# Reordering the tile turns, their fetches and the second weight load in the first projection pass of layer C, on the tensor and scalar engines

A Trainium2 kernel in raw Bass, reviewed for correctness before it was run.

## The reference

~~~python
import numpy as np
import jax
import jax.numpy as jnp
def _softmax(x, axis=-1):
    return jax.nn.softmax(x, axis=axis)
def _gelu(x):
    return jax.nn.gelu(x, approximate=True)
def _silu(x):
    return jax.nn.silu(x)
def _sigmoid(x):
    return jax.nn.sigmoid(x)
def _layernorm(x, axis=-1, eps=1e-05):
    m = jnp.mean(x, axis=axis, keepdims=True)
    v = jnp.var(x, axis=axis, keepdims=True)
    return (x - m) / jnp.sqrt(v + eps)
def _scatter_add(tgt, idx, src, axis=0):
    return tgt.at[idx].add(src)
def _segment_sum(src, seg, n):
    return jax.ops.segment_sum(src, seg, n)
kernel_name = 'mk_gnn_resnorm_d2_gnn_r8_26290f'
def setup_inputs(seed: int=0):
    np.random.seed(seed)
    _w = jnp.asarray
    def _rec_inputs():
        import jax
        import jax.numpy as jnp
        _gk = jax.random.key(seed)
        x = -0.0001126 + 1 * jax.random.normal(jax.random.fold_in(_gk, 1), (1250, 768), jnp.float32)
        src = jax.random.randint(jax.random.fold_in(_gk, 2), (40000,), 0, 1250, jnp.int32)
        dst = jax.random.randint(jax.random.fold_in(_gk, 3), (40000,), 0, 1250, jnp.int32)
        _o = jnp.argsort(dst, stable=True)
        src = src[_o]
        dst = dst[_o]
        edge_type_3 = jax.random.randint(jax.random.fold_in(_gk, 12), (40000,), 0, 3, jnp.int32)
        return (x, src, dst, edge_type_3)
    x, src, dst, edge_type_3 = _rec_inputs()
    def _L0_gnn_setup():
        import jax, jax.numpy as jnp
        import numpy as np
        N = 1250
        E = 20000
        D = 768
        H1, C1 = (4, 192)
        H2, C2 = (2, 96)
        EPS = 1e-05
        NEG_SLOPE = 0.2
        def layer_norm(x, g, b):
            mu = x.mean(-1, keepdims=True)
            var = ((x - mu) ** 2).mean(-1, keepdims=True)
            return (x - mu) * jax.lax.rsqrt(var + EPS) * g + b
        def gat_conv(x, src, dst, W, a_src, a_dst, bias, H, C, n):
            h = (x @ W).reshape(n, H, C)
            s_src = (h * a_src).sum(-1)
            s_dst = (h * a_dst).sum(-1)
            e = jax.nn.leaky_relu(s_src[src] + s_dst[dst], NEG_SLOPE)
            emax = jax.ops.segment_max(e, dst, num_segments=n)
            ee = jnp.exp(e - emax[dst])
            denom = jax.ops.segment_sum(ee, dst, num_segments=n)
            alpha = ee / denom[dst]
            out = jax.ops.segment_sum(alpha[:, :, None] * h[src], dst, num_segments=n)
            return out.reshape(n, H * C) + bias
        key = jax.random.key(seed)
        ks = jax.random.split(key, 16)
        sd = 1.0 / np.sqrt(D)
        inp = {'x': jax.random.normal(ks[0], (N, D), jnp.float32), 'edge_index': jax.random.randint(ks[1], (2, E), 0, N, jnp.int64), 'norm_g': jnp.ones((D,), jnp.float32), 'norm_b': jnp.zeros((D,), jnp.float32), 'W1': jax.random.normal(ks[2], (D, H1 * C1), jnp.float32) * sd, 'a_src1': jax.random.normal(ks[3], (H1, C1), jnp.float32) * sd, 'a_dst1': jax.random.normal(ks[4], (H1, C1), jnp.float32) * sd, 'b1': jnp.zeros((H1 * C1,), jnp.float32), 'W2': jax.random.normal(ks[5], (H1 * C1, H2 * C2), jnp.float32) * sd, 'a_src2': jax.random.normal(ks[6], (H2, C2), jnp.float32) * sd, 'a_dst2': jax.random.normal(ks[7], (H2, C2), jnp.float32) * sd, 'b2': jnp.zeros((H2 * C2,), jnp.float32), 'Wu': jax.random.normal(ks[8], (D + H2 * C2, D), jnp.float32) / np.sqrt(D + H2 * C2), 'bu': jnp.zeros((D,), jnp.float32)}
        return inp
    _L0_gnn_all = _L0_gnn_setup()
    _L0_gnn_in = {k: v for k, v in _L0_gnn_all.items() if k in ('norm_g', 'norm_b', 'W1', 'a_src1', 'a_dst1', 'b1', 'W2', 'a_src2', 'a_dst2', 'b2', 'Wu', 'bu')}
    del _L0_gnn_all
    def _L1_gnn_setup():
        import jax, jax.numpy as jnp
        import numpy as np
        NEG_SLOPE = 0.2
        EPS = 1e-16
        N_NODES = 4096
        N_EDGES = 20000
        DIM = 768
        HEADS1 = 4
        OUT1 = DIM // HEADS1
        HEADS2 = 1
        OUT2 = DIM
        N_REL = 3
        def rgat_conv(x, W, q, k, b, src, dst, etype, heads, out_ch, n_nodes):
            xr = jnp.einsum('nd,rdf->rnf', x, W)
            oi = xr[etype, dst]
            oj = xr[etype, src]
            qi = oi @ q
            kj = oj @ k
            alpha = jax.nn.leaky_relu(qi + kj, NEG_SLOPE)
            m = jax.ops.segment_max(alpha, dst, num_segments=n_nodes)
            e = jnp.exp(alpha - m[dst])
            z = jax.ops.segment_sum(e, dst, num_segments=n_nodes)
            a = e / (z[dst] + EPS)
            msg = (a[:, :, None] * oj.reshape(-1, heads, out_ch)).reshape(-1, heads * out_ch)
            out = jax.ops.segment_sum(msg, dst, num_segments=n_nodes)
            return out + b
        key = jax.random.key(seed)
        ks = jax.random.split(key, 12)
        s = 0.02
        return {'x': jax.random.normal(ks[0], (N_NODES, DIM), dtype=jnp.float32), 'edge_index': jax.random.randint(ks[1], (2, N_EDGES), 0, N_NODES, dtype=jnp.int64), 'edge_type': jax.random.randint(ks[2], (N_EDGES,), 0, N_REL, dtype=jnp.int64), 'W1': jax.random.normal(ks[3], (N_REL, DIM, HEADS1 * OUT1), dtype=jnp.float32) * s, 'q1': jax.random.normal(ks[4], (HEADS1 * OUT1, HEADS1), dtype=jnp.float32) * s, 'k1': jax.random.normal(ks[5], (HEADS1 * OUT1, HEADS1), dtype=jnp.float32) * s, 'b1': jnp.zeros((HEADS1 * OUT1,), dtype=jnp.float32), 'W2': jax.random.normal(ks[6], (N_REL, DIM, HEADS2 * OUT2), dtype=jnp.float32) * s, 'q2': jax.random.normal(ks[7], (HEADS2 * OUT2, HEADS2), dtype=jnp.float32) * s, 'k2': jax.random.normal(ks[8], (HEADS2 * OUT2, HEADS2), dtype=jnp.float32) * s, 'b2': jnp.zeros((HEADS2 * OUT2,), dtype=jnp.float32)}
    _L1_gnn_all = _L1_gnn_setup()
    _L1_gnn_in = {k: v for k, v in _L1_gnn_all.items() if k in ('W1', 'q1', 'k1', 'b1', 'W2', 'q2', 'k2', 'b2')}
    del _L1_gnn_all
    return {'x': x, 'src': src, 'dst': dst, 'edge_type_3': edge_type_3, 'L0_gnn_norm_g': _L0_gnn_in['norm_g'], 'L0_gnn_norm_b': _L0_gnn_in['norm_b'], 'L0_gnn_W1': _L0_gnn_in['W1'], 'L0_gnn_a_src1': _L0_gnn_in['a_src1'], 'L0_gnn_a_dst1': _L0_gnn_in['a_dst1'], 'L0_gnn_b1': _L0_gnn_in['b1'], 'L0_gnn_W2': _L0_gnn_in['W2'], 'L0_gnn_a_src2': _L0_gnn_in['a_src2'], 'L0_gnn_a_dst2': _L0_gnn_in['a_dst2'], 'L0_gnn_b2': _L0_gnn_in['b2'], 'L0_gnn_Wu': _L0_gnn_in['Wu'], 'L0_gnn_bu': _L0_gnn_in['bu'], 'L1_gnn_W1': _L1_gnn_in['W1'], 'L1_gnn_q1': _L1_gnn_in['q1'], 'L1_gnn_k1': _L1_gnn_in['k1'], 'L1_gnn_b1': _L1_gnn_in['b1'], 'L1_gnn_W2': _L1_gnn_in['W2'], 'L1_gnn_q2': _L1_gnn_in['q2'], 'L1_gnn_k2': _L1_gnn_in['k2'], 'L1_gnn_b2': _L1_gnn_in['b2']}
def reference(x, src, dst, edge_type_3, L0_gnn_norm_g, L0_gnn_norm_b, L0_gnn_W1, L0_gnn_a_src1, L0_gnn_a_dst1, L0_gnn_b1, L0_gnn_W2, L0_gnn_a_src2, L0_gnn_a_dst2, L0_gnn_b2, L0_gnn_Wu, L0_gnn_bu, L1_gnn_W1, L1_gnn_q1, L1_gnn_k1, L1_gnn_b1, L1_gnn_W2, L1_gnn_q2, L1_gnn_k2, L1_gnn_b2):
    import jax
    import jax.numpy as jnp
    def _L0_gnn_ref(x, edge_index, norm_g, norm_b, W1, a_src1, a_dst1, b1, W2, a_src2, a_dst2, b2, Wu, bu):
        import jax, jax.numpy as jnp
        import numpy as np
        N = 1250
        E = 20000
        D = 768
        H1, C1 = (4, 192)
        H2, C2 = (2, 96)
        EPS = 1e-05
        NEG_SLOPE = 0.2
        def layer_norm(x, g, b):
            mu = x.mean(-1, keepdims=True)
            var = ((x - mu) ** 2).mean(-1, keepdims=True)
            return (x - mu) * jax.lax.rsqrt(var + EPS) * g + b
        def gat_conv(x, src, dst, W, a_src, a_dst, bias, H, C, n):
            h = (x @ W).reshape(n, H, C)
            s_src = (h * a_src).sum(-1)
            s_dst = (h * a_dst).sum(-1)
            e = jax.nn.leaky_relu(s_src[src] + s_dst[dst], NEG_SLOPE)
            emax = jax.ops.segment_max(e, dst, num_segments=n)
            ee = jnp.exp(e - emax[dst])
            denom = jax.ops.segment_sum(ee, dst, num_segments=n)
            alpha = ee / denom[dst]
            out = jax.ops.segment_sum(alpha[:, :, None] * h[src], dst, num_segments=n)
            return out.reshape(n, H * C) + bias
        loops = jnp.arange(N, dtype=edge_index.dtype)
        src = jnp.concatenate([edge_index[0], loops])
        dst = jnp.concatenate([edge_index[1], loops])
        x_norm = layer_norm(x, norm_g, norm_b)
        out1 = gat_conv(x_norm, src, dst, W1, a_src1, a_dst1, b1, H1, C1, N)
        out2 = gat_conv(out1, src, dst, W2, a_src2, a_dst2, b2, H2, C2, N)
        combined = jnp.concatenate([x, out2], axis=-1)
        return combined @ Wu + bu
    def _L1_gnn_ref(x, edge_index, edge_type, W1, q1, k1, b1, W2, q2, k2, b2):
        import jax, jax.numpy as jnp
        import numpy as np
        NEG_SLOPE = 0.2
        EPS = 1e-16
        N_NODES = 4096
        N_EDGES = 20000
        DIM = 768
        HEADS1 = 4
        OUT1 = DIM // HEADS1
        HEADS2 = 1
        OUT2 = DIM
        N_REL = 3
        def rgat_conv(x, W, q, k, b, src, dst, etype, heads, out_ch, n_nodes):
            xr = jnp.einsum('nd,rdf->rnf', x, W)
            oi = xr[etype, dst]
            oj = xr[etype, src]
            qi = oi @ q
            kj = oj @ k
            alpha = jax.nn.leaky_relu(qi + kj, NEG_SLOPE)
            m = jax.ops.segment_max(alpha, dst, num_segments=n_nodes)
            e = jnp.exp(alpha - m[dst])
            z = jax.ops.segment_sum(e, dst, num_segments=n_nodes)
            a = e / (z[dst] + EPS)
            msg = (a[:, :, None] * oj.reshape(-1, heads, out_ch)).reshape(-1, heads * out_ch)
            out = jax.ops.segment_sum(msg, dst, num_segments=n_nodes)
            return out + b
        src, dst = (edge_index[0], edge_index[1])
        n = x.shape[0]
        h = rgat_conv(x, W1, q1, k1, b1, src, dst, edge_type, HEADS1, OUT1, n)
        h = jax.nn.elu(h)
        out = rgat_conv(h, W2, q2, k2, b2, src, dst, edge_type, HEADS2, OUT2, n)
        return out
    edge_index = jnp.stack([src, dst])
    x = _layernorm(x + _L0_gnn_ref(x, edge_index, L0_gnn_norm_g, L0_gnn_norm_b, L0_gnn_W1, L0_gnn_a_src1, L0_gnn_a_dst1, L0_gnn_b1, L0_gnn_W2, L0_gnn_a_src2, L0_gnn_a_dst2, L0_gnn_b2, L0_gnn_Wu, L0_gnn_bu), axis=-1)
    x = _layernorm(x + _L1_gnn_ref(x, edge_index, edge_type_3, L1_gnn_W1, L1_gnn_q1, L1_gnn_k1, L1_gnn_b1, L1_gnn_W2, L1_gnn_q2, L1_gnn_k2, L1_gnn_b2), axis=-1)
    return x
_drawn_inputs = setup_inputs
def setup_inputs(seed=0):
    import zlib
    import numpy as np
    out = dict(_drawn_inputs(seed))
    spreads = {'L0_gnn_norm_g': (1.0, 0.6),
     'L0_gnn_norm_b': (0.0, 0.1),
     'L0_gnn_b1': (0.0, 0.1),
     'L0_gnn_b2': (0.0, 0.1),
     'L0_gnn_bu': (0.0, 0.1),
     'L1_gnn_b1': (0.0, 0.1),
     'L1_gnn_b2': (0.0, 0.1)}
    factors = {'L0_gnn_a_src1': 5.578,
     'L0_gnn_a_dst1': 8.0,
     'L0_gnn_a_src2': 8.0,
     'L0_gnn_a_dst2': 8.0,
     'L1_gnn_W1': 3.914,
     'L1_gnn_q1': 8.0,
     'L1_gnn_k1': 8.0,
     'L1_gnn_q2': 8.0,
     'L1_gnn_k2': 8.0}
    for name, (base, spread) in spreads.items():
        noise = np.random.default_rng([zlib.crc32(name.encode()), seed]).standard_normal(out[name].shape)
        drawn = base * np.exp(spread * noise) if base else spread * noise
        out[name] = jnp.asarray(drawn.astype(out[name].dtype))
    for name, factor in factors.items():
        out[name] = (out[name] * factor).astype(out[name].dtype)
    return out
~~~

## The kernel before

This version passed the check below.

Parts that the change does not touch are left out, as marked.

~~~python
from contextlib import ExitStack, contextmanager
import numpy as np
import concourse.bass as bass
from concourse import mybir
F32 = mybir.dt.float32
F16 = mybir.dt.float16
BF16 = mybir.dt.bfloat16
I32 = mybir.dt.int32
U16 = mybir.dt.uint16
ALU = mybir.AluOpType
ACT = mybir.ActivationFunctionType
AX = mybir.AxisListType
P = 128
N = 1250
D = 768
T = (N + P - 1) // P
NP = T * P
LAST = N - (T - 1) * P
DT = D // P
NE = 40000
EC = 125
NCH = NE // EC
W = 16
W_SHIFT = 4
NW = NP // W
WROW = T * 3 * W
WKEY = 512
SRC_SHIFT = 7
TAB_C0 = 96
RELS = 3
TOTAL = RELS
BIG = 1.0e30
EPS_LN = 1e-5
EPS_Z = 1e-16
WCH = 6
OH = 3
SLOW = 2
ALO = 4
ALL_LO = range(17, 27)
BANKS = 4
BANKS_USED = 3
M_UNITS = 16
M_WINDOWS, G_WINDOWS, STATS_WINDOWS = (1, 18), (22, 76), (4, 18)
SQRT_AFTER, RECIPROCAL_AFTER, CENTRE_FROM, CENTRES = 18, 22, 19, 2
TOTAL_AFTER = [max(8 * (t + 1) + 5, 33 + 2 * t) for t in range(T)]
MASK_RING, MASKS_OUT, TOTALS, LAG = 3, 5, 5, 3
S_ROWS_AT, S_LOAD_AT = 12, 15
PAIR_AT = {"a": (5, 6, 8, 11), "c": (1, 2, 4, 7)}
SEARCHES_LATE = [(2, 2), (4, 3)]
PQ_GROUP_C, PQ_MASK_C, EXP_GROUP_C = 42, 46, 57
# ... lines 51 to 72 left out
HA = H2 + 1 + 4
A = Conv("a", [TOTAL], 4, HA, 2 * HA, 0, 4, 1, False, 0)
A_COLS = [2 * HA + 2 * A.RH, 2 * HA]
B = Conv("b", [TOTAL], 2, H2W, 0, 8, 2, 1, False, 0)
C = Conv("c", [0, 1, 2], 4, 192, 384, 8, 4, 1, True, 1)
DD = Conv("d", [0, 1, 2], 1, 768, 0, 32, 1, 1, True, 0)
CONVS = [A, B, C, DD]
PQ_UP = [1, 3, 4, 6]
MAX_A = [th for step in range(T + LAG) for th in [*((step, h) for h in range(2) if step < T),
                                                  *((step - LAG, h) for h in range(2, 4) if step >= LAG)]]
MAX_A_AT = {th: i + 1 for i, th in enumerate(MAX_A)}
VCOLS = 38
RHS = HA + 2
U_GROUPS = 2 * T
U_EARLY, U_PQ, U_BEFORE = 1, 10, 15
U_AFTER_STEP = {i: (U_BEFORE + n // 2, n % 2) for n, i in enumerate([1, 2, 5, 6, 9, 10, 13, 14, 16, 17])}
XE_B = 3
B2_AFTER = [5, 7]
U_RING = 3
TH, FH = T // 2, D // 2
STEPS_D = RELS * TH
PAIRS_D = [(r, p) for r in range(RELS) for p in range(TH)]
PRODUCTS = "P1 P2 P6 P7 P5 P3 P4".split()
A_SLOTS, H_SLOTS, H_PITCH = 4, 4, 386
SPARE = 3
BLOCKS = 4
QH, QE = FH // 2, FH // 2 + 6
UNITS = [(r, h) for r in range(RELS) for h in range(2)]
ROUNDS = len(UNITS) * TH
TILES_D = [t + half * TH for t in range(TH) for half in range(2)]
SAVE_ORDER = [*range(T - 4, T), *range(T - 4)]
LAST_BEFORE_UP = 4
LAST_SAVE_ORDER = [0, 5, 2, 3, 4, 6, 7, 8, 9, 1]
ORDER_D = [(q + late, name) for q in range(ROUNDS + 1)
           for late, name in ((0, "P1"), (-1, "P7"), (0, "P2"), (-1, "P4"), (0, "P5"), (-1, "P3"), (0, "P6"))
           if 0 <= q + late < ROUNDS]
DONE_D = {key: i + 1 for i, key in enumerate(ORDER_D)}
S_ROUND, MAX_ROUND, PQ_ROUND = 6, 8, 25
FIRST_STEP_D = 27
SAVE_AT = 1
OUT_AT = 9
RING = 5
MAXG = NW * NCH
STEP_CREDIT = 30
SAVE_AFTER = 2
Y_FIRST = 3
SHARED = 4
def gnn_program(nc, t_in, out):
    with ExitStack() as ctx:
        def sb(name, shape, dt):
            return ctx.enter_context(nc.sbuf_tensor(name, shape, dt))
        def sem(name):
            return ctx.enter_context(nc.semaphore(name))
        def dram(name, shape, dt):
            return nc.dram_tensor(name, shape, dt, kind="Internal").ap()
# ... lines 128 to 160 left out
        ps = ctx.enter_context(nc.psum_tensor("ps", [P, 8 * 512], F32))
# ... lines 162 to 168 left out
        XT_END = DT * NP
# ... lines 170 to 180 left out
        WG_END = WG1_AT + DT * A_COLS[1]
# ... lines 182 to 220 left out
        WTH = DT * (D // 2)
        wt_half = [carve(work, i % 3 * WTH, WTH).rearrange("p (f d) -> p f d", f=DT) for i in range(12)]
        WT_HALVES = [(c, r, h) for c in (C, DD) for r in range(RELS) for h in range(2)]
# ... lines 224 to 231 left out
        MASKS = [(TOTAL, 0)] + [m for t in range(T) for m in [*[(TOTAL, t + 1)] * (t + 1 < T), *((r, t) for r in range(RELS))]]
# ... lines 233 to 248 left out
        RAW = 4 * 3 * QE
# ... lines 250 to 319 left out
        BASE_FIRST = [t for t in range(T) if (t + 1) * D <= 2560 or t * D >= 2560 + T * H2C]
        BASE_LAST = [t for t in range(T) if t not in BASE_FIRST]
        BASE_SETS = [BASE_FIRST[0:1], BASE_FIRST[1:3], BASE_LAST, BASE_FIRST[3:]]
        base_set = lambda t: [t in b for b in BASE_SETS].index(True)
        sbc_c = [v.rearrange("p (h n) -> p h n", h=2) for v in (flat_f[TOTAL][:, 0:2 * NP], carve(feat, 0, 2 * NP))]
        SETS_C = [(p, r) for p in range(2) for r in range(RELS)]
# ... lines 326 to 414 left out
        y_mm_used = sem("y_mm_used")
        y_in, y_mm = [sem(f"y_in{i}") for i in range(len(BASE_SETS))], sem("y_mm")
        n_std, n_sqrt, y_done = sem("n_std"), sem("n_sqrt"), sem("y_done")
        y_out = sem("y_out")
# ... lines 419 to 440 left out
        TB = 2
# ... lines 442 to 750 left out
        def _(pe):
# ... lines 752 to 966 left out
            def project_d(ci, s):
                def turn(e):
                    pe.wait_ge(elu_done, e + 1)
                    if e:
# ... lines 971 to 1012 left out
                        if p == 0:
                            pe.wait_ge(d_w, 4 * u + 3)
                    elif name == "P4":
                        at, left, right, start = x_bank, xT[:, 3:6, high], t4, False
                        pe.wait_ge(d_c, q + 1)
                        if p == 0:
                            pe.wait_ge(d_w, 4 * u + 4)
                    else:
                        at, left, right, start = z_bank, xs[2][:, :, low], b22, False
                        pe.wait_ge(d_c22, q + 1)
                    n_ = QE if ext else QH
                    for j in range(3):
                        last = mm(bank(at, n_), left[:, j, :], right[:, j, 0:n_], start=(start and j == 0), stop=(j == 2),
                                  skip_group_check=True)
                    last.then_inc(d_prod, 1)
                def turn_rows(ready, count, columns, number, turned_rows, part):
                    if part:
                        pe.wait_ge(d_rows, 1 if ready is sd_done else 2)
                    else:
                        pe.wait_ge(ready, count)
                    for t in range(8) if part == 0 else range(8, T):
                        o = 6 * 512 + t % 8 * P
                        last = nc.tensor.transpose(ps[0:number, o:o + P], columns[:, t, 0:number], identf[:, :])
                    last.then_inc(turned_rows, 1)
                turn(0)
                turn(1)
                pe.wait_ge(*sems[C].saved.at(6 * T))
                for q, name in ORDER_D:
                    product(q, name)
                    for part, after in enumerate(("P1", "P4")):
                        round_ = q + part
                        if name == after and round_ < TH - 1 and (part == 0 or round_):
                            turn(2 * round_ + 2 + part)
                        if name == after and round_ == S_ROUND:
                            turn_rows(sd_done, ci, sd, RELS, srow_t, part)
                        if name == after and round_ == PQ_ROUND:
                            turn_rows(pq_ready, PQ_UP[ci], pq, 2 * RELS, pq_t, part)
                    if (q, name) == (0, "P2"):
                        turn(3)
            def layer(ci, c, ph):
                s = sems[c]
                def turn(t):
                    pe.wait_ge(y_done, t + 1)
                    if t:
                        pe.wait_ge(*s.xt_done.at(t))
                    for j in range(DT):
                        at = 2 * 512 + j * P
                        last = nc.tensor.transpose(ps[:, at:at + P], featv[:, t, j * P:(j + 1) * P], identf[:, :])
                    last.then_inc(s.turned.sem, 1)
                def second_layer(t):
                    if t:
                        pe.wait_ge(y_mm_used, t)
                    for h in range(2):
                        for q in range(2):
                            last = mm(bank(4 + h * 2 + q, 384 + q), o2T[h][0:K2, t * P:(t + 1) * P],
                                      wub[0:K2, h, q * 384:(q + 1) * 384 + q], start=True, stop=True)
                    last.then_inc(y_mm, 1)
                def turn_rows(ready, count, columns, number, turned_rows):
                    pe.wait_ge(ready, count)
                    at = rows_bank(c) * 512
                    for t in range(T):
                        last = nc.tensor.transpose(ps[0:number, at + t * P:at + (t + 1) * P],
                                                   columns[:, t, 0:number], identf[:, :])
                    last.then_inc(turned_rows, 1)
                if c is B:
                    turn_rows(sd_done, ci, sd, c.RH, srow_t)
                    for g in range(U_EARLY, U_BEFORE):
                        if g == U_PQ:
                            turn_rows(pq_ready, PQ_UP[ci], pq, 2 * c.RH, pq_t)
                        u_group(g)
                        if g in B2_AFTER:
                            bias_product(B2_AFTER.index(g))
                    b_attention(s)
                    pe.wait_ge(o2_copied, 1)
                    keep_clock(24, 2 * 512)
                    end_phase(pe, ph)
                    return
                def project(n):
                    i, t = n // T, n % T
                    if t == 0:
                        pe.wait_ge(*s.w_in[i % 2].at(16 * (i // 2 + 1)))
                    if n == 0:
                        pe.wait_ge(v_in, ci - 1)
                    if i == 0:
                        pe.wait_ge(*s.xt_done.at(t + 1))
                        if n >= 2:
                            pe.wait_ge(*s.proj_ev.at(n - 1))
                    else:
                        pe.wait_ge(*s.proj_ev.at(n - 3))
                    cols = c.columns(i)
                    wv = wring[i % 2][:, 0:DT * cols].rearrange("p (j c) -> p j c", j=DT)
                    for j in range(DT):
                        last = mm(bank(n % 4 if i else n % 2, cols), xT[:, j, t * P:(t + 1) * P], wv[:, j, :],
                                  start=(j == 0), stop=(j == DT - 1))
                    last.then_inc(s.proj_mm.sem, 1)
                if c is C:
                    second_layer(0)
                    keep_clock(24, 512)
                    second_layer(1)
                    keep_clock(24, 512)
                    turn(0)
                    keep_clock(16, 512)
                    for t in range(T):
                        if t + 2 < T:
                            second_layer(t + 2)
                        project(t)
                        if t + 1 < T:
                            turn(t + 1)
                if c is DD:
                    project_d(ci, s)
                elif c is not A:
                    for n in range(T, len(c.pieces) * T):
                        if n == c.s_rows_at:
                            turn_rows(sd_done, ci, sd, c.RH, srow_t)
                        if n == PQ_GROUP_C:
                            pe.wait_ge(pq_ready, PQ_UP[ci])
                            turn_pair(c, 0)
                        project(n)
                    end_phase(pe, ph)
                if c is not DD:
                    pe.wait_ge(ones, 1 if c is A else ci)
                    body = c.unroll * c.R
                    hx = hx_a if c is A else hx_c
                    with trips(pe, c) as it:
                        for i in range(body * T):
                            m, k = i // T, i % T
                            u, r = m // c.R, m % c.R
                            n = it * (body * T) + i
                            if i == PAIR_AT[c.name][1]:
                                pe.wait_ge(pq_ready, PQ_UP[ci] + 1)
                                turn_pair(c, 1)
                            if i == c.R * T:
                                pe.wait_ge(pq_c, PQ_UP[ci] + 1)
                            pe.wait_ge(*s.p_ready.at(n + 1))
                            pe.wait_ge(*s.hx_in[i % RING].at(it * (16 * body * T // RING) + 16 * (i // RING + 1)))
                            for t in range(T):
                                if r == 0 and k == 0 and t % TB == 0:
                                    ahead = t - (T - SHARED) + TB if t >= T - SHARED else 0
                                    pe.wait_ge(*s.saved.at((it * c.unroll + u) * T + (T + ahead)))
                                last = mm(sums_at(c, t, u), xe_of(c)[i % RING][:, t * P:(t + 1) * P],
                                          hx[:, i % RING, 0:1 + c.width],
                                          start=(r == 0 and k == 0 and t % TB == 0), stop=(r == c.R - 1 and k == T - 1),
                                          skip_group_check=True)
                            last.then_inc(s.p_used.sem, 1)
                else:
                    for g in range(TH):
                        for m in range(STEPS_D):
                            n = g * STEPS_D + m
                            pe.wait_ge(d_ready, n + 1)
                            a = a_slot[n % A_SLOTS]
                            if n == 0:
                                pe.wait_ge(d_c21, ROUNDS)
                                pe.wait_ge(d_c12, ROUNDS)
                            if n == 1:
                                pe.wait_ge(ones, ci)
                            for i, name in enumerate(PRODUCTS):
                                if g and m == 0:
                                    if i == 0 and g >= 2:
                                        pe.wait_ge(d_sums, 6 * (g - 1))
                                    if i == 1:
                                        pe.wait_ge(d_p1, g)
                                    if i >= 2:
                                        pe.wait_ge(d_sums, 6 * (g - 1) + i - 1)
                                at, block_, width = {
                                    "P1": (0, 0, FH + 1), "P2": (2, 1, FH + 1), "P5": (4, 2, FH + 1), "P3": (7, 3, FH),
                                    "P7": (6, 4, FH), "P6": (5, 5, FH), "P4": (3, 6, FH)}[name]
                                last = mm(bank(product_bank(g, i), width), a[:, at * P:(at + 1) * P], h_block(n, block_, width),
                                          start=(m == 0), stop=(m == STEPS_D - 1), skip_group_check=True)
                                if m == STEPS_D - 1 and i < 6:
                                    last.then_inc(d_mm, 1)
                            last.then_inc(d_used, 1)
            layer(0, A, 0)
            pe.wait_ge(u_diag, 1)
            pe.wait_ge(*sems[A].saved.at(5 * T))
            for g in range(U_EARLY):
                u_group(g)
            end_phase(pe, 1)
            layer(1, B, 2)
            layer(2, C, 3)
            layer(3, DD, 5)
        @block.scalar
        def _(act):
            act.wait_ge(e_in, 16 * 3)
            act.dma_start(wt_a.rearrange("p (f d) -> p f d", f=8), t_in["wt_a"].rearrange("(f p) d -> p f d", p=96)).then_inc(wt_a_in, 16)
            s = sems[A]
            def m_unit(i):
                if i == 0:
                    act.wait_ge(rhs_in, 16)
                    act.wait_ge(vb_done, 1)
                    vb = bank(7, 32)[0:96, :].rearrange("p (f h q) -> p f h q", f=8, h=2)
                    for q in range(2):
                        last = nc.scalar.activation(rhs[:, :, H2 + 1 + 2 * q:H2 + 3 + 2 * q], vb[:, :, :, q], ACT.Copy)
                    last.then_inc(rhs_ready, 1)
                elif i <= 2 * DT:
                    j, p = (i - 1) // 2, (i - 1) % 2
                    act.wait_ge(m_done, i)
                    o = bank(3 + p, 2 * RHS).rearrange("p (h c) -> p h c", h=2)
                    nc.scalar.activation(wg[p][:, j, 0:2 * HA].rearrange("p (h c) -> p h c", h=2), o[:, :, 0:HA], ACT.Copy)
                    nc.scalar.activation(wg[0][:, j, 2 * HA:].rearrange("p (q h) -> p h q", q=2)[:, 2 * p:2 * p + 2, :],
                                         o[:, :, HA:RHS], ACT.Copy).then_inc(m_copied, 1)
                elif i == 2 * DT + 1:
                    act.wait_ge(rows2_mm, 1)
                    for p in range(2):
                        nc.scalar.activation(rows2[:, p * A_COLS[0]:p * A_COLS[0] + A_COLS[p]],
                                             ps[0:96, (5 + p) * 512:(5 + p) * 512 + A_COLS[p]], ACT.Copy,
                                             scale=scale2[:, 0:1]).then_inc(rows2_copied, 1)
                elif i == 2 * DT + 3:
                    act.wait_ge(crow_mm, 1)
                    nc.scalar.activation(brow[:, 0:H2W], bank(7, H2W), ACT.Copy)
                    nc.scalar.activation(brow[:, H2W + 1:HA], bank(7, HA - H2W - 1, H2W + 1), ACT.Copy)
                    nc.scalar.activation(sconst[:, :], bank(7, A.RH, 256), ACT.Copy).then_inc(crow_saved, 1)
            def deviations():
# ... lines 1225 to 1343 left out
            def project_d(ci, s):
                def elu_exp(e):
                    act.wait_ge(elu_min, e + 1)
                    nc.scalar.activation(spare[e % SPARE], spare[e % SPARE], ACT.Exp).then_inc(elu_e, 1)
                def fetch_turned(e):
                    t = TILES_D[e]
                    act.wait_ge(*s.turned.at(e + 1))
# ... lines 1351 to 1388 left out
                for e in range(2):
                    fetch_turned(e)
                    elu_exp(e + 2)
                for q in range(ROUNDS + 1):
                    if q < ROUNDS:
                        keep_a(q)
                    if q < TH - 1:
                        fetch_turned(2 * q + 2)
                    if q == S_ROUND:
                        copy_rows(srow_t, ci, RELS, srow_c, 0)
# ... lines 1399 to 1403 left out
                    if q < TH - 1:
                        fetch_turned(2 * q + 3)
                    for e in range(2 * q + 4, min(2 * q + 6, T)):
                        elu_exp(e)
                    if q == S_ROUND:
                        copy_rows(srow_t, ci, RELS, srow_c, 1)
                        nc.scalar.activation(s02[:, :, 0:RELS], sd[:, :, 0:RELS], ACT.Copy, scale=0.2)
                    if q == PQ_ROUND:
                        copy_rows(pq_t, PQ_UP[ci], 2 * RELS, pq_c, 1)
                    if q >= 2:
                        store(q - 2)
                    if q < ROUNDS:
                        keep_b(q)
                    if q == TH - 2:
                        w_load_d(act, s, 1)
                    if q >= TH and q % TH == 0 and q // TH + 1 < len(UNITS):
                        act.wait_ge(d_prod, DONE_D[q - 1, "P3"])
                        w_load_d(act, s, q // TH + 1)
                    if q == FIRST_STEP_D + 1:
                        exp_d(0)
                store(ROUNDS - 1)
            def layer(ci, c, ph):
                s = sems[c]
                def w_load(i):
                    r, cc = c.pieces[i]
                    src = t_in["w_" + c.name]
                    act.dma_start(wring[i % 2][:, 0:DT * c.columns(i)].rearrange("p (j c) -> p j c", j=DT)[:, :, 0:c.piece],
                                  src[r * D:(r + 1) * D, cc:cc + c.piece].rearrange("(j p) c -> p j c", p=P)) \
                        .then_inc(s.w_in[i % 2].sem, 16)
                def y_deviation(t):
                    act.wait_ge(n_std, t + 1)
                    nc.scalar.activation(sdev[:, 0, t:t + 1], mv[:, t, 1:2], ACT.Sqrt, bias=epsc[:, 0:1]).then_inc(n_sqrt, 1)
                def fetch_turned(t):
                    act.wait_ge(*s.turned.at(t + 1))
                    nc.scalar.activation(xT[:, :, t * P:(t + 1) * P], ps[:, 2 * 512:2 * 512 + D].rearrange("p (j n) -> p j n", j=DT),
                                         ACT.Copy).then_inc(s.xt_done.sem, 1)
                def copy_rows(turned_rows, count, number, copied):
                    act.wait_ge(turned_rows, count)
                    at = rows_bank(c) * 512
                    nc.scalar.activation(rows_of(c)[0:number, :], ps[0:number, at:at + NP], ACT.Copy).then_inc(copied, 1)
                if c is B:
                    parts = h2[:, :, H2 + 2:H2 + 6]
                    nc.scalar.activation(s02[:, :, 0:2], parts[:, :, 0:2], ACT.Copy, scale=0.2)
                    nc.scalar.activation(sd[:, :, 0:4], parts, ACT.Copy).then_inc(sd_done, 1)
                    copy_rows(srow_t, ci, c.RH, srow_c)
                    def u_fetch(g):
                        t, q = g // 2, g % 2
                        if q == 0 and t >= 3:
                            act.wait_ge(u_out[t % 3], 16 * (t // 3))
                        act.wait_ge(u_mm, g + 1)
                        nc.scalar.activation(u_stage[t % 3][:, q * 384:(q + 1) * 384], bank(u_bank(g), 384), ACT.Copy) \
                            .then_inc(u_ev, 1)
                        if q:
                            if t + U_RING < T:
                                x_tile_load(act, t + U_RING)
                            act.wait_ge(u_ev, g + 1)
                            act.dma_start(base_d[t * P:(t + 1) * P, :], u_stage[t % 3]).then_inc(u_out[t % 3], 16)
                    def bias_row(h):
                        act.wait_ge(b2_mm, h + 1)
                        nc.scalar.activation(wub[0:1, h, 0:D].rearrange("p (q c) -> p q c", q=2),
                                             ps[0:1, 3 * 512:5 * 512].rearrange("p (q c) -> p q c", q=2)[:, :, 0:384],
                                             ACT.Copy).then_inc(wub_ready, 1)
                    def exp_b(i):
                        act.wait_ge(*s.x_ready.at(i + STEP_CREDIT + 1))
                        nc.scalar.activation(xe_b[i % XE_B], xe_b[i % XE_B], ACT.Exp, bias=s02[:, i % T, i // T:i // T + 1],
                                             scale=0.8).then_inc(s.exp_done.sem, 1)
                    for g in range(U_BEFORE - 1):
                        if g == U_PQ:
                            copy_rows(pq_t, PQ_UP[ci], 2 * c.RH, pq_c)
                        u_fetch(g)
                        if g in B2_AFTER:
                            bias_row(B2_AFTER.index(g))
                    exp_b(0)
                    u_fetch(U_BEFORE - 1)
                    for i in range(1, B.heads * T):
                        exp_b(i)
                        if i - 2 in U_AFTER_STEP and U_AFTER_STEP[i - 2][1]:
                            u_fetch(U_AFTER_STEP[i - 2][0])
                        if i in (T + 3, 2 * T - 1):
                            u = 0 if i < 2 * T - 1 else 1
                            act.wait_ge(*s.p_used.at(RING + (u + 1) * T))
                            nc.scalar.activation(o2T[u][0:K2, :], ps[0:K2, u * 3 * 512:u * 3 * 512 + NP],
                                                 ACT.Copy).then_inc(o2_copied, 1)
                    end_phase(act, ph)
                    return
                def fetch_projected(n):
                    (r, cc), i, t = c.pieces[n // T], n // T, n % T
                    b = n % 4 if i else n % 2
                    act.wait_ge(*s.proj_mm.at(n + 1))
                    if n >= 3:
                        act.wait_ge(*s.hx_out[n % 3].at(16 * (n // 3)))
                    if i == 0:
                        sums = bank(b, 2 * c.RH, c.piece)
                        nc.scalar.activation(s02[:, t, 0:c.RH], sums[:, 0:c.RH], ACT.Copy, scale=0.2)
                        last = nc.scalar.activation(sd[:, t, 0:2 * c.RH], sums, ACT.Copy)
                        if t == T - 1:
                            last.then_inc(sd_done, 1)
                    nc.scalar.activation(stage[n % 3][:, 0:c.piece], bank(b, c.piece), ACT.Copy).then_inc(s.proj_ev.sem, 1)
                    act.wait_ge(*s.proj_ev.at(n + 1))
                    to = hx_d[(r * T + t) * P:(r * T + t + 1) * P, cc:cc + c.piece]
                    act.dma_start(to, stage[n % 3][:, 0:c.piece]).then_inc(s.hx_out[n % 3].sem, 16)
                    if t == T - 1 and i + 2 < len(c.pieces):
                        w_load(i + 2)
                if c is C:
                    w_load(0)
                    y_deviation(0)
                    fetch_turned(0)
                    for t in range(T):
                        if t + 1 < T:
                            y_deviation(t + 1)
                        fetch_projected(t)
                        if t + 1 < T:
                            fetch_turned(t + 1)
                        if t == T - 2:
                            act.wait_ge(y_mm, T)
                            w_load(1)
                def exp(n, i, k, rh, n_):
                    act.wait_ge(*s.x_ready.at(n + STEP_CREDIT + 1))
                    w_ = xe_of(c)[i % RING][:, 0:n_]
                    nc.scalar.activation(w_, w_, ACT.Exp,
                                         bias=s02[:, k, bass.ds(rh, 1)], scale=0.8).then_inc(s.exp_done.sem, 1)
                if c is C:
                    for n in range(T, len(c.pieces) * T):
                        if n == c.s_rows_at:
                            act.wait_ge(y_out, 16 * T)
                            copy_rows(srow_t, ci, c.RH, srow_c)
                        if n == PQ_GROUP_C:
                            copy_pair(ci, c, 0)
                        fetch_projected(n)
                        if n == EXP_GROUP_C:
                            exp(0, 0, 0, 0, NP)
                    end_phase(act, ph)
                if c is DD:
                    project_d(ci, s)
                if c is not DD:
                    body = c.unroll * c.R
                    with trips(act, c) as it:
                        for i in range(body * T):
                            m, k = i // T, i % T
                            u, r = m // c.R, m % c.R
                            if i:
                                exp(i, i, k, r * c.heads + u, NP)
                            if i == PAIR_AT[c.name][2]:
                                copy_pair(ci, c, 1)
                else:
                    def f_norm(t):
                        act.wait_ge(n_std, T + t + 1)
                        nc.scalar.activation(sdev[:, 0, t:t + 1], mv[:, t, 1:2], ACT.Sqrt, bias=epsc[:, 0:1]).then_inc(n_sqrt, 1)
                    def copy_p1(g):
                        act.wait_ge(d_mm, 6 * g + 1)
                        if g:
                            act.wait_ge(d_sums, 6 * (g - 1) + 2)
                        nc.scalar.activation(p1_sb, bank(product_bank(g, 0), FH + 1), ACT.Copy).then_inc(d_p1, 1)
                    for g in range(TH):
                        for m in range(STEPS_D):
                            if g or m:
                                exp_d(g * STEPS_D + m)
                            if g and m == SAVE_AT + 1:
                                copy_p1(g - 1)
                            if g and m in (SAVE_AT + 3, SAVE_AT + 4):
                                f_norm(2 * (g - 1) + m - SAVE_AT - 3)
                    copy_p1(TH - 1)
                    for q in range(2):
                        f_norm(2 * (TH - 1) + q)
            layer(0, A, 0)
            end_phase(act, 1)
            layer(1, B, 2)
            layer(2, C, 3)
            layer(3, DD, 5)
        @block.vector
        def _(dve):
            v = nc.vector
            n_link = [0]
            def link(ins):
                n_link[0] += 1
                ins.then_inc(s_dve, 1)
                dve.wait_ge(s_dve, n_link[0])
            def norm_stats(x, t, std):
                for q in range(2):
                    st = v.bn_stats(stat[:, t, q, :], x[:, q * 384:(q + 1) * 384])
                link(st)
                ins = v.bn_aggr(mv[:, t, :], stat[:, t, :, :].rearrange("p a b -> p (a b)"))
                if std is not None:
                    ins.then_inc(std, 1)
                return ins
            def norm_apply(o, x, t):
                link(v.reciprocal(sdev[:, 1, t:t + 1], sdev[:, 0, t:t + 1]))
                return v.tensor_scalar(o, x, mv[:, t, 0:1], sdev[:, 1, t:t + 1], ALU.subtract, ALU.mult)
            v.memset(cmin, 1.0e4)
            link(v.memset(cmax, -1.0))
            v.memset(x_tiles[T - 1][LAST // 32 * 32:, :], 0.0).then_inc(s_last, 1)
            dve.wait_ge(s_const, 14)
            dve.wait_ge(s_chunkin, 32)
            tail = NCH - 2 * P
            v.tensor_scalar(winc[:, 0:2, :], dstc[:, 0:2, :], W_SHIFT, None, ALU.logical_shift_right)
            link(v.tensor_scalar(winc[0:tail, 2, :], dstc[0:tail, 2, :], W_SHIFT, None, ALU.logical_shift_right))
            v.tensor_reduce(cmin[:, 0:2], winc[:, 0:2, :], AX.X, ALU.min)
            v.tensor_reduce(cmin[0:tail, 2:3], winc[0:tail, 2, :], AX.X, ALU.min)
            v.tensor_reduce(cmax[:, 0:2], winc[:, 0:2, :], AX.X, ALU.max)
            v.tensor_reduce(cmax[0:tail, 2:3], winc[0:tail, 2, :], AX.X, ALU.max)
            v.tensor_scalar(cidm, cid, -1000.0, None, ALU.add)
            link(v.tensor_scalar(cidp, cid, 1.0, None, ALU.add))
            by_chunk = lambda ap: ap.rearrange("p (a w) -> p a w", w=1).broadcast_to([P, 3, NW])
            windows = iota_w.rearrange("p (a w) -> p a w", a=1).broadcast_to([P, 3, NW])
            v.tensor_tensor(from_w, windows, by_chunk(cmin), ALU.is_ge)
            link(v.tensor_tensor(upto_w, windows, by_chunk(cmax), ALU.is_le))
            link(v.tensor_tensor(from_w, from_w, upto_w, ALU.mult))
            link(v.tensor_tensor(act_w[:, 0, :, :], from_w, by_chunk(cidm), ALU.mult))
            v.tensor_tensor(act_w[:, 1, :, :], from_w, by_chunk(cidp), ALU.mult)
            link(v.tensor_scalar(act_w[:, 0, :, :], act_w[:, 0, :, :], 1000.0, None, ALU.add))
            v.nop().then_inc(bnd_ready, 1)
            dve.wait_ge(e_in, 16 * 3)
            v.memset(brow[:, H2W:H2W + 1], 1.0)
            v.tensor_scalar(win_i[0:EC, :], dst_i[0:EC, :], W_SHIFT, None, ALU.logical_shift_right)
            link(v.tensor_scalar(tile_i[0:EC, :], src_i[0:EC, :], SRC_SHIFT, None, ALU.logical_shift_right))
            link(v.scalar_tensor_tensor(keyf[0:EC, :], win_i[0:EC, :], float(WKEY - W), dst_i[0:EC, :], ALU.mult, ALU.add))
            link(v.scalar_tensor_tensor(keyf[0:EC, :], typ_i[0:EC, :], float(T * W), keyf[0:EC, :], ALU.mult, ALU.add))
            dve.wait_ge(bnd_turned, 1)
            v.tensor_reduce(bcol[0:NW, 2:3], ps[0:NW, 4 * 512:4 * 512 + 3 * P], AX.X, ALU.min)
            link(v.tensor_reduce(bcol[0:NW, 3:4], ps[0:NW, 5 * 512:5 * 512 + 3 * P], AX.X, ALU.max))
            link(v.tensor_scalar(bcol[0:NW, 0:1], bcol[0:NW, 2:3], float(NCH - WCH), None, ALU.min))
# ... lines 1625 to 1772 left out
            def first_norm():
                for t in range(T):
# ... lines 1775 to 1777 left out
                    dve.wait_ge(y_in[base_set(t)], 16 * len(BASE_SETS[base_set(t)]))
                    dve.wait_ge(y_mm, t + 1)
                    link(v.tensor_scalar(zc[:, 0:2], own[:, :, 1, 384], 1.0e-30, None, ALU.max))
                    link(v.reciprocal(rz[:, 0:2], zc[:, 0:2]))
# ... lines 1782 to 1975 left out
            def layer(ci, c, ph):
                s = sems[c]
                H, R, RH = c.heads, c.R, c.RH
# ... lines 1979 to 2076 left out
            def attention(ci, c, ph):
                s = sems[c]
                H, R = c.heads, c.R
# ... lines 2080 to 2083 left out
                if c is not DD:
                    body = c.unroll * R
                    S_ = body * T
# ... lines 2087 to 2211 left out
_INPUTS = ["x", "x_t", "src", "dst", "edge_type", "dst_rows", "cols", "rhs",
           "wt_a", "wt_b", "wt_c", "wt_d", "w_c", "w_d", "Wu", "b2_col", "bias_c",
           "bias_d", "bias_u"]
def kernel(**inputs):
# ... lines 2216 to 2243 left out
    for name in _INPUTS:
        v = np.ascontiguousarray(lay[name])
        arrays[f"in_{name}"] = v
        t_in[name] = nc.dram_tensor(f"in_{name}", v.shape, mybir.dt.from_np(v.dtype), kind="ExternalInput").ap()
    out = nc.dram_tensor("out", (N, D), F32, kind="ExternalOutput").ap()
# ... lines 2249 to 2252 left out
~~~

## The change

The change moves the load of layer C's second weight piece from the end of tile T-2 to the start of tile T-3. The DMA then has more time to land before the second pass over the tiles begins. On the same trip, tile T-2 is turned and fetched before tile T-3 is projected, so its columns of `xT` are ready early. The tensor and scalar streams get matching reorderings, and the other trips keep their order.

~~~diff
--- before.py
+++ after.py
@@ -1114,10 +1114,12 @@
                     keep_clock(16, 512)
                     for t in range(T):
                         if t + 2 < T:
                             second_layer(t + 2)
+                        if t == T - 3:
+                            turn(t + 1)
                         project(t)
-                        if t + 1 < T:
+                        if t + 1 < T and t != T - 3:
                             turn(t + 1)
                 if c is DD:
                     project_d(ci, s)
                 elif c is not A:
@@ -1508,16 +1510,17 @@
                     w_load(0)
                     y_deviation(0)
                     fetch_turned(0)
                     for t in range(T):
+                        if t == T - 3:
+                            act.wait_ge(y_mm, T)
+                            w_load(1)
+                            fetch_turned(t + 1)
                         if t + 1 < T:
                             y_deviation(t + 1)
                         fetch_projected(t)
-                        if t + 1 < T:
+                        if t + 1 < T and t != T - 3:
                             fetch_turned(t + 1)
-                        if t == T - 2:
-                            act.wait_ge(y_mm, T)
-                            w_load(1)
                 def exp(n, i, k, rh, n_):
                     act.wait_ge(*s.x_ready.at(n + STEP_CREDIT + 1))
                     w_ = xe_of(c)[i % RING][:, 0:n_]
                     nc.scalar.activation(w_, w_, ACT.Exp,
~~~

## The check

The check is the build for the chip, then a run in the instruction-level simulator with its race detector on. The run must end, and the outputs must be finite and agree with the reference within bounds. The ways it can end:

A. it passes
B. a data race: two accesses to the same memory (SBUF, PSUM or DRAM) that nothing orders, a PSUM bank conflict among them
C. a semaphore race: a wait that different increments can meet, or an increment or clear that is not ordered with a wait and can change what the wait sees
D. deadlock or hang: instructions wait on each other for ever, whether the build finds the cycle, the simulator stops, or the run times out
E. NaN or inf turns up in an output or on the way
F. wrong values: finite, but they differ from the reference by more than the check allows
G. a read of memory that was never written or still holds another tile's data, or an access out of bounds
H. the build refuses the kernel: no space, an operand or instruction that the hardware rules do not allow, or a check of the builder such as low-precision accumulation
I. the chip stops the program with an error

## The review, before the run

N = 1250 gives T = 10, so the changed trip is t = 7. It now handles tile 8 early on both engines.

**Order of waits on the changed trip (least trusted).**
- Before the change, the scalar engine ran `y_deviation(8)`, `fetch_projected(7)`, `fetch_turned(8)` at t = 7. On every trip the square root for tile t+1 preceded the fetch of turned tile t+1.
- After the change, the scalar stream at t = 7 is `act.wait_ge(y_mm, T)`, `w_load(1)`, `fetch_turned(8)`, `y_deviation(8)`, `fetch_projected(7)`.
- `fetch_turned(8)` starts with `act.wait_ge(*s.turned.at(t + 1))`, which asks for nine turns. The ninth is the tensor engine's `turn(8)`.
- `turn(8)` starts with `pe.wait_ge(y_done, t + 1)`, so `y_done` must be 9, meaning tile 8 of `featv` is normalised.
- Vector normalises through `norm_apply`, which takes `v.reciprocal(sdev[:, 1, t:t + 1], sdev[:, 0, t:t + 1])`. In this phase, column 8 of `sdev[:, 0]` is written only by the Sqrt in `y_deviation(8)`, which raises `n_sqrt` to 9.
- Earlier trips have run `y_deviation(0)` to `y_deviation(7)`, so `n_sqrt` is 8. The ninth Sqrt sits behind `fetch_turned(8)` in the same in-order scalar stream.
- The cycle is scalar on `turned` 9, tensor on `y_done` 9, vector on `n_sqrt` 9, and scalar again. No other engine is shown producing `sdev` in this phase.
- Vector's wait on `n_sqrt` is in a part left out. Without it the reciprocal would read an unordered `sdev`, and the version before passed with the race detector on.

**Does execution reach that point?**
- `act.wait_ge(y_mm, T)` needs `second_layer(9)`, which the tensor engine issues at t = 7 before `turn(8)`.
- That product waits for `y_mm_used` at 9, so vector has consumed tile 8's sums. This comes ahead of the statistics and needs no square root of tile 8.
- `turn(7)` needs `y_done` 8, and `y_deviation(7)` ran at t = 6. The scalar engine therefore passes the `y_mm` wait, issues the load and stops on `turned`.

**Relative order of tensor and scalar.** Tensor does `turn(8)` then `project(7)`; scalar does `fetch_turned(8)` then `fetch_projected(7)`. These agree, so this pair alone closes no cycle. `turn(8)` also waits for `xt_done` 8, satisfied by `fetch_turned(7)` at t = 6.

**PSUM.** `turn` writes banks 2 and 3, `project` on the first piece uses banks 0 and 1, and `second_layer` uses banks 4 to 7. The move brings no two of these into one bank. Reuse of banks 2 and 3 stays guarded by `xt_done`.

**Counts.** Each of ten turns and ten fetches still occurs once and in tile order. At t = 8 the guard `t != T - 3` is true, so `turn(9)` and `fetch_turned(9)` remain. `w_load(1)` is still issued once, with the same `w_in[1]` increment of 16.

**`xT`.** `fetch_turned(8)` writes columns 1024 to 1151, while `project(7)` reads columns 896 to 1023. They are disjoint.

**`wring[1]`.** The load keeps its `y_mm` wait, which covers the second-layer operands. It used to follow `fetch_turned(9)` as well, so it also followed `y_done` 10. If that ring half shares space with something vector reads for tiles 8 or 9, the earlier load could race. The carving is not shown, so a small chance remains.

**Numerics, shapes and dtypes.** No operand changes, only the order of instructions.

Chances: A 3%, B 4%, C 1%, D 90%, E 0.5%, F 0.5%, G 0.5%, H 0.3%, I 0.2%.

Forecast: D

## The result

The version deadlocked.

~~~text
DeadlockException: Deadlock detected!
simulate(): machine quiescent with 9 timeline(s) still parked — deadlock:
  core 0 I-12264: parked on SemWait { wait: SyncWait { sync_type: semaphore, id: 185, ant_name: Some("layers_turned"), wait_mode: sem_ge_imm, wait_value: Some(9), wait_reg: None }, receive_overhead_ns: 8 }
  core 0 I-12266: parked on DeviceAcquire { device: Engine { engine: Activation, component: WAIT_STAGE }, role: OTHER, parts: DeviceParts { mask: 65535, mode: 0 } }
  core 0 I-12268: parked on DeviceAcquire { device: Engine { engine: Activation, component: WAIT_STAGE }, role: OTHER, parts: DeviceParts { mask: 65535, mode: 0 } }
  core 0 I-20194: parked on SemWait { wait: SyncWait { sync_type: semaphore, id: 220, ant_name: Some("n_sqrt"), wait_mode: sem_ge_imm, wait_value: Some(9), wait_reg: None }, receive_overhead_ns: 7 }
  core 0 I-20196: parked on DeviceAcquire { device: Engine { engine: DVE, component: WAIT_STAGE }, role: OTHER, parts: DeviceParts { mask: 65535, mode: 0 } }
  core 0 I-20198: parked on DeviceAcquire { device: Engine { engine: DVE, component: WAIT_STAGE }, role: OTHER, parts: DeviceParts { mask: 65535, mode: 0 } }
  core 0 I-23394: parked on SemWait { wait: SyncWait { sync_type: semaphore, id: 100, ant_name: Some("phase"), wait_mode: sem_ge_imm, wait_value: Some(20), wait_reg: None }, receive_overhead_ns: 8 }
  core 0 I-393: parked on SemWait { wait: SyncWait { sync_type: semaphore, id: 221, ant_name: Some("y_done"), wait_mode: sem_ge_imm, wait_value: Some(9), wait_reg: None }, receive_overhead_ns: 0 }
  core 0 I-4228: parked on SemWait { wait: SyncWait { sync_type: semaphore, id: 221, ant_name: Some("y_done"), wait_mode: sem_ge_imm, wait_value: Some(9), wait_reg: None }, receive_overhead_ns: 12 }
  Core 0: ACT waits for PE, PE waits for DVE, DVE waits for ACT.
  The program has branches, so an instruction said to be still to come may never run.
  Core 0: ACT is stuck at I-12264 (Activation, kernel.py:1440): layers_turned (Sem185) is 8 and must be >= 9. PE I-4234 (Matmult, kernel.py:1060) would add 1, but comes 6 instructions after I-4228, where PE is stuck; 11 more instructions would add to it.
  Core 0: PE is stuck at I-4228 (EventSemaphore, just before kernel.py:1060): y_done (Sem221) is 8 and must be >= 9. DVE I-20196 (TensorScalarPtr, kernel.py:1594) would add 1, but comes 1 instruction after I-20194, where DVE is stuck; 1 more instruction would add to it.
[cut]
~~~

## The repair

A later version passed the same check. Against the failing version:

~~~diff
--- before.py
+++ after.py
@@ -1109,22 +1109,22 @@
                     second_layer(0)
                     keep_clock(24, 512)
                     second_layer(1)
                     keep_clock(24, 512)
                     turn(0)
                     keep_clock(16, 512)
                     for t in range(T):
                         if t + 2 < T:
                             second_layer(t + 2)
-                        if t == T - 3:
+                        if T - 3 <= t < T - 1:
                             turn(t + 1)
                         project(t)
-                        if t + 1 < T and t != T - 3:
+                        if t < T - 3:
                             turn(t + 1)
                 if c is DD:
                     project_d(ci, s)
                 elif c is not A:
                     for n in range(T, len(c.pieces) * T):
                         if n == c.s_rows_at:
                             turn_rows(sd_done, ci, sd, c.RH, srow_t)
                         if n == PQ_GROUP_C:
                             pe.wait_ge(pq_ready, PQ_UP[ci])
@@ -1505,26 +1505,29 @@
                     to = hx_d[(r * T + t) * P:(r * T + t + 1) * P, cc:cc + c.piece]
                     act.dma_start(to, stage[n % 3][:, 0:c.piece]).then_inc(s.hx_out[n % 3].sem, 16)
                     if t == T - 1 and i + 2 < len(c.pieces):
                         w_load(i + 2)
                 if c is C:
                     w_load(0)
                     y_deviation(0)
                     fetch_turned(0)
                     for t in range(T):
+                        if t < T - 2:
+                            y_deviation(t + 1)
                         if t == T - 3:
                             act.wait_ge(y_mm, T)
                             w_load(1)
+                        if T - 3 <= t < T - 1:
                             fetch_turned(t + 1)
-                        if t + 1 < T:
-                            y_deviation(t + 1)
+                        if t == T - 3:
+                            y_deviation(t + 2)
                         fetch_projected(t)
-                        if t + 1 < T and t != T - 3:
+                        if t < T - 3:
                             fetch_turned(t + 1)
                 def exp(n, i, k, rh, n_):
                     act.wait_ge(*s.x_ready.at(n + STEP_CREDIT + 1))
                     w_ = xe_of(c)[i % RING][:, 0:n_]
                     nc.scalar.activation(w_, w_, ACT.Exp,
                                          bias=s02[:, k, bass.ds(rh, 1)], scale=0.8).then_inc(s.exp_done.sem, 1)
                 if c is C:
                     for n in range(T, len(c.pieces) * T):
                         if n == c.s_rows_at:
~~~

## Which parts matter

Each of these was run through the same check:

- only the part of the repair at lines 1118 to 1121 (from `if t == T - 3:`) of the failing version: deadlocked, as before
- only the part of the repair at lines 1514 to 1514 (from `if t == T - 3:`) of the failing version: failed with a data race ("RaceCondition: Single-core race (core 0) / WRITE(sdev) without proper synchronization with prior op WRITE(sdev) which is Activation instruction #735, but this WRITE is only synchronized with Activation instructions through #733. / Prior Instruction I-12188 : ACT Activation wait:S[n_std]>=2 out=[dt.float32@sdev_set+1:[[20, 128], [1, 1]]] in=[dt.float32@mv_set+3:[[20, 128], [1, 1]], dt.float32@epsc_set:[[1, 128], [1, 1]], 1, 0] func=ActivationFunctionType.Sqrt  update:S[n_sqrt]++1")
- only the part of the repair at lines 1517 to 1521 (from `fetch_turned(t + 1)`) of the failing version: deadlocked, as before
- the repair without its part at lines 1118 to 1121 (from `if t == T - 3:`) of the failing version: passed the check
- the repair without its part at lines 1514 to 1514 (from `if t == T - 3:`) of the failing version: deadlocked, as before
- the repair without its part at lines 1517 to 1521 (from `fetch_turned(t + 1)`) of the failing version: failed with a data race ("RaceCondition: Single-core race (core 0) / WRITE(sdev) without proper synchronization with prior op WRITE(sdev) which is Activation instruction #735, but this WRITE is only synchronized with Activation instructions through #733. / Prior Instruction I-12188 : ACT Activation wait:S[n_std]>=2 out=[dt.float32@sdev_set+1:[[20, 128], [1, 1]]] in=[dt.float32@mv_set+3:[[20, 128], [1, 1]], dt.float32@epsc_set:[[1, 128], [1, 1]], 1, 0] func=ActivationFunctionType.Sqrt  update:S[n_sqrt]++1")

## Why

**The fault.** It lies in the scalar stream of layer C. With T = 10, `if t == T - 3:` is true on trip t = 7. The order of calls there is `act.wait_ge(y_mm, T)`, `w_load(1)`, `fetch_turned(t + 1)`, `y_deviation(t + 1)`, `fetch_projected(t)`. So `fetch_turned(8)` stands above `y_deviation(8)`. Before the change, `y_deviation(8)` came first, in the same trip.

**The cycle, each engine in its own code order.**
- Scalar: the waiter comes first. `act.wait_ge(*s.turned.at(t + 1))` for tile 8 asks for nine turns. The holder comes below it: the Sqrt of `y_deviation(8)`, which would raise `n_sqrt` from 8 to 9.
- Vector: the wait for `n_sqrt` >= 9 comes first. Next comes the TensorScalarPtr instruction that would raise `y_done` to 9. The tool places it one instruction after I-20194, where vector is stuck; it matches the `v.tensor_scalar(...)` in `norm_apply`.
- Tensor: `pe.wait_ge(y_done, t + 1)` in `turn(8)` comes first. The six transposes follow, and the last of them adds to `turned`. The tool counts the same six instructions.

The counts agree with the message: `layers_turned` is 8 and needs 9, `y_done` is 8 and needs 9, and vector is parked on `n_sqrt` >= 9. Scalar waits for tensor, tensor for vector, and vector for scalar. The scalar engine had already passed `y_mm`, so the early weight load is not in the cycle. Of the other parked timelines, one more wait on `y_done` and one on `phase` are not in the tool's cycle; the four parked on a WAIT_STAGE are instructions queued on the scalar and vector engines.

**What removes it.** The scalar lines do.
- `if t < T - 2: y_deviation(t + 1)` at the head of the trip puts the Sqrt of tile 8 above `fetch_turned(8)`.
- The part at 1517 to 1521 deletes the old call below.
- The same part advances `fetch_turned(9)` on trip 8, and adds `y_deviation(t + 2)` on trip 7 to supply tile 9's Sqrt before it.

This is a cure, because the ninth `n_sqrt` no longer depends on the ninth turn.

**What the partial runs decide.**
- The two scalar parts need each other. With the part at 1514 but not the one at 1517, each early `y_deviation` is issued twice. The race names the Sqrt with `S[n_std]>=2` that writes `sdev_set+1`. That is `y_deviation(1)`, doubled on trip t = 0. These runs therefore say nothing about the deadlock on trip 7.
- With the part at 1517 but not the one at 1514, `y_deviation(1)` to `y_deviation(8)` are never issued. By the code, such a run would stop at tile 1, because the Sqrt that should raise `n_sqrt` to 2 is missing there. The messages of those two runs are not printed.
- The tensor-engine part has nothing to do with the fault: alone it still deadlocks, and the rest of the repair passes without it. It moves `turn(9)` ahead of `project(8)` to match the new scalar order.

**Not settled.** No run isolates the swap alone. The smallest edit the evidence points to is to move `if t + 1 < T: y_deviation(t + 1)` above `if t == T - 3:` in the failing version and change nothing else (not run). Advancing `fetch_turned(9)` looks like a further reordering rather than part of the cure; it was not tested apart from the other lines of its part.

## On a chip

It would hang on a chip too: three engines wait on semaphores that only instructions queued behind those waits can raise. The Trainium skill page "Debugging Trainium Hangs" names an unsatisfiable set of semaphore waits as a cause of hangs, and the PSUM page states that the ScalarE and VectorE queues are strict FIFO. The cycle itself rests on the code and the tool's message; no chip run is shown.

## The review in hindsight

The review was right and named the same cycle as the tool: "scalar on `turned` 9, tensor on `y_done` 9, vector on `n_sqrt` 9, and scalar again". The deciding step was to write out the scalar stream of trip t = 7 and ask which instruction raises `n_sqrt` to 9. It found that `y_deviation(8)` "sits behind `fetch_turned(8)` in the same in-order scalar stream".

It also compared the tensor and scalar orders as a pair, found that they agree, and did not stop there. The third engine, vector, closes the cycle.

One link was inferred. Vector's wait on `n_sqrt` lies in lines left out, and the review said so and argued for it from the version that passed; the message confirms it. The statement that the `y_mm` wait needs no square root of tile 8 also leaned on lines not printed, and the run bears it out.

The leftover worry about loading `wring[1]` early did not come true in the repair, which keeps the load on that trip, now after `y_deviation(8)`, and passes. The failing version, with the load above that Sqrt, never ran past the deadlock.

## What to carry to other kernels

When a wait is moved up in one engine's stream, list every increment it now stands in front of, and follow each one through all the engines until it either returns to that wait or ends. Two engines whose orders agree with each other can still be part of a cycle through a third. When a call is hoisted, delete the old call in the same edit: in the runs above, the hoist without the deletion raced, and the deletion without the hoist deadlocked.
